# A change to a kernel

A Trainium2 kernel in raw Bass. Each change is traced through the code before it is run; then its result is given, and at the end why.

## The inputs

From the reference program:

~~~python
kernel_name = 'mk_metaformer_d1_conv_nchw256_95ed28'
~~~

The reference program's inputs, by name, type and shape:

~~~text
x: float32 [1, 256, 96, 96]
L0_conv_Wq: float32 [256, 256]
L0_conv_bq: float32 [256]
L0_conv_Wk: float32 [256, 256]
L0_conv_bk: float32 [256]
L0_conv_Wv: float32 [256, 256]
L0_conv_bv: float32 [256]
L0_ffn_attention_mask: float32 [8, 1, 1, 4096]
L0_ffn_wr: float32 [256, 1]
L0_ffn_br: float32 [1]
L0_ffn_w1: float32 [256, 1024]
L0_ffn_b1: float32 [1024]
L0_ffn_w2: float32 [1024, 256]
L0_ffn_b2: float32 [256]
~~~

## The kernel

This version passes the check below. Parts that the changes do not touch are left out, as marked.

~~~python
import concourse.bass as bass
from concourse import mybir
from contextlib import ExitStack
import numpy as np
P = 128
C = 256
HALVES = C // P
SIDE = 96
PIX = SIDE * SIDE
THIRDS = 3
COLS = PIX // THIRDS // P
STEPS = 6
TPC = COLS // STEPS
CHUNK = TPC * P
NCHUNK = THIRDS * STEPS
TILES = THIRDS * COLS
TPS = THIRDS * TPC
DVE_TILES = TPC - 1
GROUPS = 8
HID = 1024
HT = HID // P
KEEP = PIX // 2 - 1
FT = (KEEP + P - 1) // P
FSTEPS = FT // TPS
ROW = C + 4
EPS_C, EPS_T = 1e-6, 1e-5
MAGIC = float(2 ** 23)
HALF = 0.5 - 2.0 ** -15
DIGIT = 3
SHIFTS = list(range(28, 0, -DIGIT)) + [0]
CAND = 1 << DIGIT
NO_SIGN = 0x7FFFFFFF
NOSLOT = 8191
def frequencies():
    pairs = [(0, 1), (1, 0), (1, 1), (1, -1)]
    lone = [(-2, v) for v in range(-2, 2)] + [(u, -2) for u in range(-1, 2)]
    return pairs, lone
NFUN = 23
def parts_of_products(n_exact, n):
    rows = []
    for i in range(n):
        for a, b in ((0, 0), (0, 1), (1, 0), (1, 1), (0, 2), (2, 0)):
            if i >= n_exact or b == 0:
                rows.append((i, a, b))
    return rows
REAL_ROWS = parts_of_products(1, NFUN)
IMAG_ROWS = parts_of_products(0, 14)
R1 = P
R2 = len(REAL_ROWS) - P
RI = len(IMAG_ROWS)
R2_AT = 96
CF = {}
at = 0
for name, width in (("ident", P), ("sel_0", P), ("sel_1", P), ("mask_0", 3), ("mask_1", 3), ("mask_b", 3), ("part", 1), ("magic", 1)):
    CF[name] = (at, at + width)
    at += width
NCF = at
CB = {"ones": (0, P), "tri": (P, 2 * P), "iota": (2 * P, 3 * P)}
NCB = 3 * P
def layer_kernel(nc, x, wq, wv, bias, wr, br, w1, b1, w2, const_f, const_i, const_b, fwd_basis,
# ... lines 61 to 63 left out
    ALU = mybir.AluOpType
    ACT = mybir.ActivationFunctionType
    AX = mybir.AxisListType
    table = nc.dram_tensor("token_table", [PIX, ROW], f32, kind="Internal").ap()
    def by_step(ap):
        return ap.rearrange("(b p k j) n -> b k p (j n)", b=THIRDS, p=P, k=STEPS)
    x_v, out_v, table_v = by_step(x), by_step(out), by_step(table)
    ctx = ExitStack()
    with ctx:
        def sb(name, shape, dt=f32, until=ctx):
            return until.enter_context(nc.sbuf_tensor(name, shape, dt))
        def sem(name):
            return ctx.enter_context(nc.semaphore(name))
# ... lines 77 to 82 left out
        br_s = sb("br_s", [P, 1])
        b1_s = sb("b1_s", [P, HT])
        bias_f = sb("bias_f", [3, 3 * C])
        bias_s = sb("bias_s", [3, 3 * C], bf16)
# ... lines 87 to 95 left out
        junk = sb("junk", [P, 1])
        ones_t = sb("ones_t", [P, TILES])[:, :]
        unused = sb("unused", [P, TPC, C], bf16)
        idx = sb("idx", [P, FT], i32)
        idx_get = sb("idx_get", [P, THIRDS, TPC], i32)
        idx_put = sb("idx_put", [P, THIRDS, TPC], i32)
        early = ExitStack()
        rows = sb("rows", [P, THIRDS, COLS, ROW], until=early)
        vabs = sb("vabs", [P, THIRDS, STEPS, TPC * C], until=early)
        arena = sb("arena", [P, 10752], until=early)
        early.close()
        w1_hi, w1_lo = (sb(f"w1_{x}", [P, HALVES, HID], f32r) for x in ("hi", "lo"))
        w2_hi, w2_lo = (sb(f"w2_{x}", [P, HT, C], f32r) for x in ("hi", "lo"))
        raw = ExitStack()
        w1_raw = sb("w1_raw", [P, HALVES, HID], until=raw)
        w2_raw = sb("w2_raw", [P, HT, C], until=raw)
        raw.close()
        hid_hi, hid_lo = [None] * THIRDS, [None] * THIRDS
        hid_hi[2], hid_lo[2] = (sb(f"hid_{x}2", [P, HT, CHUNK], f32r) for x in ("hi", "lo"))
        got = [sb(f"got{b}", [P, TPC, ROW]) for b in range(THIRDS)]
        ln_tok = sb("ln_tok", [P, TPC, C])
        ln_hi = [sb(f"ln_hi{b}", [P, HALVES, CHUNK], f32r) for b in range(THIRDS)]
        ln_lo = [sb(f"ln_lo{b}", [P, HALVES, CHUNK], f32r) for b in range(THIRDS)]
        act_out = sb("act_out", [P, 4, CHUNK])
        res = sb("res", [P, TPC, C])
        for b in (0, 1):
            hid_hi[b], hid_lo[b] = (sb(f"hid_{x}{b}", [P, HT, CHUNK], f32r) for x in ("hi", "lo"))
        ps = ctx.enter_context(nc.psum_tensor("ps", [P, 8, 512], f32))
        def const(name):
            return cf[:, CF[name][0]:CF[name][1]]
        def constb(name):
            return cb[:, CB[name][0]:CB[name][1]]
        rows_by_step = rows[:, :, :, :].rearrange("p b (k j) n -> p b k j n", j=TPC)
        def by_tile(v):
            return v.rearrange("p (t a) -> p t a", a=1).broadcast_to([P, TILES, FT])
        def gate_of_third(b):
            g = gate[:, :, :].rearrange("p j (m b) -> p j b m", b=THIRDS)[:, :, b:b + 1, :]
            return g.broadcast_to([P, TPC, C // GROUPS, GROUPS])
        def by_channel(row_, tiles):
            return row_.rearrange("p (a c) -> p a c", a=1).broadcast_to([P, tiles, C])
        ident = const("ident")
        def words(at_, *dims, dt=f32):
            n = int(np.prod(dims))
            flat = arena[:, at_:at_ + (n if dt != bf16 else n // 2)]
            if dt != f32:
                flat = flat.bitcast(dt)
            return flat
# ... lines 143 to 226 left out
        s3_w = sem("s3_w")
        s3_wsteps = sem("s3_wsteps")
        s3_rows = sem("s3_rows")
        s3_base = sem("s3_base")
        base_out = sem("base_out")
        table_out = sem("table_out")
        s4_step = sem("s4_step")
        s4_cnt = sem("s4_cnt")
        s4_tot = sem("s4_tot")
        s4_hi = sem("s4_hi")
        s4_oht = sem("s4_oht")
        s4_hot = sem("s4_hot")
        s4_ids = sem("s4_ids")
        s4_idx = sem("s4_idx")
        w_in = sem("w_in")
        w_hi = sem("w_hi")
        w_parts = sem("w_parts")
        s5_idx = sem("s5_idx")
        got_in = [sem(f"got_in{b}") for b in range(THIRDS)]
        s5_ln = sem("s5_ln")
        s5_base = sem("s5_base")
        s5_tr = sem("s5_tr")
        s5_lnch = sem("s5_lnch")
        s5_h = sem("s5_h")
        s5_gelu = sem("s5_gelu")
        s5_hi = sem("s5_hi")
        s5_split = sem("s5_split")
        s5_y = sem("s5_y")
        s5_res = sem("s5_res")
        scat = [sem(f"scat{b}") for b in range(THIRDS)]
        N1 = 8
        N3 = 8
        block = ctx.enter_context(nc.Block())
        @block.sync
        def _(sp):
            for b in range(THIRDS):
                sp.dma_start(rows[:, b, 0:TPC, 0:C], x_v[b, 0].rearrange("p (j n) -> p j n", j=TPC)).then_inc(x_in[b], 16)
            sp.dma_start(cf[:, :], const_f).then_inc(first_in, 16)
            sp.dma_start(bias_f[:, :], bias).then_inc(first_in, 16)
            sp.dma_start(cb[:, :], const_b).then_inc(first_in, 16)
            sp.dma_start(wv_s[:, :, :], wv.rearrange("(h p) n -> p h n", p=P)).then_inc(first_in, 16)
            with sp.Fori(1, STEPS) as k:
                for b in range(THIRDS):
                    sp.wait_ge(x_in[b], 16 * k)
# ... lines 271 to 281 left out
            def store_rows(k):
                for b in range(THIRDS):
                    sp.wait_ge(s3_rows, k + 1)
                    sp.dma_start(table_v[b, bass.ds(k, 1)].rearrange("k p (j n) -> p (k j) n", j=TPC),
                                 rows[:, b, bass.ds(TPC * k, TPC), :]).then_inc(table_out, 16)
            def store_base(k):
                for b in range(THIRDS):
                    sp.wait_ge(s3_base, THIRDS * k + b + 1)
                    sp.dma_start(out_v[b, bass.ds(k, 1)].rearrange("k p n -> p k n"),
                                 vabs[:, b, bass.ds(k, 1), :]).then_inc(base_out, 16)
            def load_inv(k, b):
                sp.wait_ge(s3_ri, HALVES * (THIRDS * (k - 1) + b + 1))
                sp.dma_start(inv[b], inv_basis[b, bass.ds(k, 1)].rearrange("k p s n -> p (k s) n")).then_inc(inv_in[b], 16)
            def load_x(k, b):
                if not isinstance(k, int) or k >= 1:
                    sp.wait_ge(s3_x1, THIRDS * (k - 1) + b + 1)
                sp.dma_start(x_again[b], x_v[b, bass.ds(k, 1)].rearrange("k p n -> p (k n)")).then_inc(x_back[b], 16)
# ... lines 299 to 309 left out
            for b in range(THIRDS):
                load_x(2, b)
            with sp.Fori(4, STEPS) as k:
                load_inv(k, 0)
                load_inv(k, 1)
# ... lines 315 to 323 left out
            store_base(STEPS - 4)
            with sp.Fori(STEPS - 3, STEPS) as k:
                store_rows(k)
                store_base(k)
# ... lines 328 to 332 left out
        def _(pool):
            def scale_shift(k):
                pairs = ((1, DVE_TILES, TPC), (2, 0, TPC))
                for b, j0, j1 in pairs:
                    v = vabs[:, b, bass.ds(k, 1), j0 * C:j1 * C].rearrange("p k (j c) -> p (k j) c", c=C)
                    ins = pool.tensor_tensor(v, v, by_channel(row_scale, j1 - j0), ALU.mult)
                ins.then_inc(s2_pprod, 1)
                pool.wait_ge(s2_pprod, k + 1)
                for b, j0, j1 in pairs:
                    v = vabs[:, :, :, :].rearrange("p b k (j c) -> p b (k j) c", c=C)[:, b, bass.ds(TPC * k + j0, j1 - j0), :]
                    ins = pool.tensor_tensor(v, v, by_channel(row_shift, j1 - j0), ALU.add)
                ins.then_inc(s2_psum, 1)
            pool.wait_ge(s2_rows, 1)
            with pool.Fori(0, STEPS) as k:
                scale_shift(k)
            def gate_add(k, b):
                pool.wait_ge(s3_gate, k + 1)
                r = rows[:, b, bass.ds(TPC * k, TPC), 0:C].rearrange("p j (g m) -> p j g m", m=GROUPS)
                pool.tensor_tensor(r, r, gate_of_third(b), ALU.mult).then_inc(s3_gated, 1)
                pool.wait_ge(x_back[b], 16 * (k + 1))
                pool.wait_ge(s3_gated, THIRDS * k + b + 1)
                r = rows_by_step[:, b, bass.ds(k, 1), :, 0:C].rearrange("p k j c -> p (k j) c")
                pool.tensor_tensor(r, r, x_again[b].rearrange("p (j c) -> p j c", c=C), ALU.add).then_inc(s3_x1, 1)
            def pool_squares(k):
                for h in range(HALVES):
                    pool.wait_ge(s3_sq, HALVES * (THIRDS * k + THIRDS - 1) + h + 1)
                    pool.tensor_tensor(squares[h][:, 0, :], squares[h][:, 0, :], squares[h][:, 1, :], ALU.add).then_inc(s3_psum, 1)
# ... lines 360 to 368 left out
            for raw_w, hi, lo in ((w1_raw, w1_hi, w1_lo), (w2_raw, w2_hi, w2_lo)):
                pool.tensor_tensor(lo[:, :, :], raw_w[:, :, :], hi[:, :, :].bitcast(f32), ALU.subtract).then_inc(w_parts, 1)
            def gather(b):
                for j in range(TPC):
                    pool.indirect_dma_start(got[b][:, j, :], None, table[:, :],
                                            bass.IndirectOffsetOnAxis(idx_get[:, b, j:j + 1].bitcast(u32), 0)).then_inc(got_in[b], 16)
            def scatter(b, short=False):
                for j in range(TPC):
                    n = KEEP - P * (FT - 1) if short and j == TPC - 1 else P
                    pool.indirect_dma_start(out[:, :], bass.IndirectOffsetOnAxis(idx_put[0:n, b, j:j + 1].bitcast(u32), 0),
                                            res[0:n, j, :], None).then_inc(scat[b], 16)
            pool.wait_ge(s4_hi, 1)
            pool.tensor_tensor(oh_id[:, :, 0:FT], oh_hi, by_tile(constb("iota")[:, 0:TILES]), ALU.mult).then_inc(s4_oht, 1)
# ... lines 382 to 394 left out
            for b in range(THIRDS):
                pool.wait_ge(scat[b], 16 * TPC * FSTEPS)
        @block.scalar
        def _(act):
            def earlier(k, b, n):
                return k + (b - n) // THIRDS, (b - n) % THIRDS
            def sd1_of(k):
                act.wait_ge(s1_stats, N1 * k + 4)
                act.activation(small[:, 1, :], small[:, 0, :], ACT.Sqrt).then_inc(s1_sd, 1)
            def normalise(k, b):
                if b == 0:
                    act.wait_ge(s1_norm, k + 1)
                if not isinstance(k, int) or k >= 1:
                    act.wait_ge(s1_abs, THIRDS * (k - 1) + b + 1)
                for j in range(TPC):
                    t = TPC * b + j
                    ins = act.activation(v_tok[b][:, j, :], rows[:, b, bass.ds(TPC * k + j, 1), 0:C].rearrange("p k n -> p (k n)"),
                                         ACT.Identity, bias=small[:, 5, t:t + 1], scale=small[:, 4, t:t + 1])
                ins.then_inc(s1_vtok, 1)
            def hold_v(k, b):
                act.wait_ge(s1_tr, THIRDS * k + b + 1)
                act.activation(v_st[b], ps[:, 2 * b:2 * b + 2, :].rearrange("p a n -> p (a n)"), ACT.Copy).then_inc(s1_vst, 1)
            def keep_value(k, b):
                act.wait_ge(s1_val, 2 * (THIRDS * k + b + 1))
                act.activation(rows_by_step[:, b, bass.ds(k, 1), :, 0:C].rearrange("p k j c -> p (k j) c"),
                               ps[:, 6:8, :].rearrange("p a (j c) -> p (a j) c", c=C), ACT.Copy).then_inc(s1_out, 1)
            def stage1(k, b, new=True, held=True, kept=True, sd=True):
                if held:
                    hold_v(*earlier(k, b, 1))
                if new:
                    normalise(k, b)
                if kept:
                    keep_value(*earlier(k, b, 2))
                if sd and b == THIRDS - 1:
                    sd1_of(k + 1)
            sd1_of(0)
            for b in range(THIRDS):
                stage1(0, b, held=b >= 1, kept=b >= 2)
            with act.Fori(1, STEPS - 1) as k:
                for b in range(THIRDS):
                    stage1(k, b)
# ... lines 436 to 439 left out
            def squares_of(k, b):
                for h in range(HALVES):
                    act.wait_ge(s3_ri, HALVES * (THIRDS * k + b) + h + 1)
                    if not (isinstance(k, int) and k == 0 and b == 0):
                        act.wait_ge(s3_mag, HALVES * (THIRDS * k + b - 1) + h + 1)
                    act.activation(squares[h].rearrange("p r n -> p (r n)"), ps[:, 2 * h:2 * h + 2, :].rearrange("p a n -> p (a n)"),
                                   ACT.Square).then_inc(s3_sq, 1)
            def roots_of(k, b):
                for h in range(HALVES):
                    if b < THIRDS - 1:
                        act.wait_ge(s3_sum, HALVES * ((THIRDS - 1) * k + b) + h + 1)
                    else:
                        act.wait_ge(s3_psum, HALVES * k + h + 1)
                    if h == 0 and (not isinstance(k, int) or k >= 1):
                        act.wait_ge(s3_q, 2 * (THIRDS * (k - 1) + b + 1))
                    act.activation(mag[b][:, h * CHUNK:(h + 1) * CHUNK], squares[h][:, 0, :], ACT.Sqrt).then_inc(s3_mag, 1)
            def sd_of(k):
                act.wait_ge(s3_stats, N3 * k + 4)
                act.activation(small[:, 1, :], small[:, 0, :], ACT.Sqrt).then_inc(s3_sd, 1)
            def base_of(k, b):
                act.wait_ge(s3_tail, k + 1)
                for j in range(TPC):
                    r = rows[:, b, bass.ds(TPC * k + j, 1), :].rearrange("p k n -> p (k n)")
                    ins = act.activation(vabs[:, b, bass.ds(k, 1), j * C:(j + 1) * C].rearrange("p k n -> p (k n)"), r[:, 0:C],
                                         ACT.Identity, bias=r[:, C + 1:C + 2], scale=r[:, C + 2:C + 3])
                ins.then_inc(s3_base, 1)
            def stage3(k, query=True, base=True, base_last=True, ahead=True):
                for b in range(THIRDS):
                    if query:
# ... lines 469 to 472 left out
                            squares_of(k + 1, 0)
                    if base and b == 1:
                        sd_of(k - 2)
                    if base_last and b < THIRDS - 1:
                        base_of(k - 3, b + 1)
                    if base and b == THIRDS - 1:
                        base_of(k - 2, 0)
            squares_of(0, 0)
            stage3(0, base=False, base_last=False)
            stage3(1, base=False, base_last=False)
            stage3(2, base_last=False)
            with act.Fori(3, STEPS - 1) as k:
                stage3(k)
            stage3(STEPS - 1, ahead=False)
            stage3(STEPS, query=False)
            stage3(STEPS + 1, query=False)
            for b in range(1, THIRDS):
                base_of(STEPS - 1, b)
            act.wait_ge(w_in, 32)
            act.activation(w1_hi[:, :, :], w1_raw[:, :, :], ACT.Copy).then_inc(w_hi, 1)
            act.activation(w2_hi[:, :, :], w2_raw[:, :, :], ACT.Copy).then_inc(w_hi, 1)
            def gelu(f, b):
                for t in range(HT):
                    n = HT * (THIRDS * f + b) + t
                    act.wait_ge(s5_h, n + 1)
                    if not isinstance(n, int) or n >= 4:
                        act.wait_ge(s5_split, n - 3)
                    act.activation(act_out[:, t % 4, :], ps[:, 2 + (HT * b + t) % 3, :], ACT.Gelu_apprx_tanh,
                                   bias=b1_s[:, t:t + 1]).then_inc(s5_gelu, 1)
            act.wait_ge(s4_idx, 1)
            for b in range(THIRDS):
                gelu(0, b)
            with act.Fori(1, FSTEPS) as f:
                for b in range(THIRDS):
                    gelu(f, b)
        @block.vector
        def _(dve):
            def moments(k, eps, steps, per):
                n = per * k
                dve.wait_ge(steps, n + 1)
                even, odd = stats[:, :, 1:3], stats[:, :, 4:6]
                dve.tensor_tensor(small[:, 8, :], even[:, :, 0], odd[:, :, 0], ALU.add)
                dve.tensor_tensor(small[:, 9, :], even[:, :, 0], odd[:, :, 0], ALU.subtract)
                dve.tensor_tensor(small[:, 10, :], even[:, :, 1], odd[:, :, 1], ALU.add).then_inc(steps, 1)
                dve.wait_ge(steps, n + 2)
                dve.tensor_scalar(mean, small[:, 8, :], 0.5, None, ALU.mult)
                dve.scalar_tensor_tensor(small[:, 11, :], small[:, 9, :], 0.25, small[:, 9, :], ALU.mult, ALU.mult)
                dve.tensor_scalar(small[:, 12, :], small[:, 10, :], 1.0 / C, eps, ALU.mult, ALU.add).then_inc(steps, 1)
                dve.wait_ge(steps, n + 3)
                dve.tensor_tensor(small[:, 0, :], small[:, 11, :], small[:, 12, :], ALU.add).then_inc(steps, 1)
            def rstd(k, steps, per, sd):
                n = per * k + 4
                dve.wait_ge(sd, k + 1)
                dve.reciprocal(small[:, 2, :], small[:, 1, :]).then_inc(steps, 1)
                dve.wait_ge(steps, n + 1)
                dve.tensor_tensor(small[:, 3, :], small[:, 2, :], small[:, 2, :], ALU.mult).then_inc(steps, 1)
# ... lines 529 to 533 left out
            splits = [0]
            def split(signal, dst, src, masks, r, p, m):
                def step(*ins):
                    splits[0] += 1
                    ins[-1].then_inc(signal, 1)
                    dve.wait_ge(signal, splits[0])
                step(dve.tensor_copy(p[0], src))
                step(dve.tensor_tensor(r[0], src, p[0], ALU.subtract))
                step(dve.tensor_copy(p[1], r[0]))
                step(dve.tensor_tensor(r[1], r[0], p[1], ALU.subtract))
                step(dve.tensor_copy(p[2], r[1]))
                each = list(enumerate(masks))
# ... lines 546 to 551 left out
            def statistics1(k, b):
                dve.wait_ge(x_in[b], 16 * (k + 1))
                for j in range(TPC):
                    ins = dve.bn_stats(stats[:, TPC * b + j, :], rows[:, b, bass.ds(TPC * k + j, 1), 0:C].rearrange("p k n -> p (k n)"))
                if b == THIRDS - 1:
                    ins.then_inc(s1_stats, 1)
            def norm(k):
                rstd(k, s1_stats, N1, s1_sd)
                dve.scalar_tensor_tensor(small[:, 5, :], mean, -1.0, small[:, 4, :], ALU.mult, ALU.mult).then_inc(s1_norm, 1)
            def extremes(k, b):
                c = THIRDS * k + b
                v = vabs[:, b, bass.ds(k, 1), :].rearrange("p k n -> p (k n)")
                dve.wait_ge(s1_vtok, c + 1)
                dve.tensor_single_scalar(v.bitcast(i32), v_tok[b].rearrange("p j c -> p (j c)").bitcast(i32), NO_SIGN, ALU.bitwise_and).then_inc(s1_abs, 1)
                dve.wait_ge(s1_abs, c + 1)
                dve.wait_ge(s1_mm, c + 1)
                dve.tensor_tensor(a_max, a_max, v, ALU.max)
                dve.tensor_tensor(a_min, a_min, v, ALU.min).then_inc(s1_mm, 1)
            def stage1(k, ahead=True):
                for b in range(THIRDS):
                    if ahead:
                        statistics1(k + 1, b)
                    if ahead and b == THIRDS - 1:
                        moments(k + 1, EPS_C, s1_stats, N1)
                    if ahead and b == THIRDS - 1:
                        dve.wait_ge(s1_vtok, THIRDS * (k + 1))
                        norm(k + 1)
                    extremes(k, b)
# ... lines 580 to 583 left out
            dve.wait_ge(first_in, 16 * 4)
            one = [[v.rearrange("p (a n) -> p a n", a=1) for v in vs] for vs in ((bias_s[:, :], bias_f[:, :]), resid_b, part_b, picked_b)]
            split(bias_parts, *one[0], [const("mask_b")[0:3, :]], *one[1:])
            with dve.Fori(0, STEPS - 1) as k:
                stage1(k)
            stage1(STEPS - 1, ahead=False)
# ... lines 590 to 598 left out
            dve.wait_ge(s1_ext, n + 1)
            dve.tensor_tensor(fin[:, 2, :], fin[:, 0, :], fin[:, 1, :], ALU.subtract).then_inc(s1_ext, 1)
            dve.wait_ge(s1_ext, n + 2)
            dve.reciprocal(fin[:, 5, :], fin[:, 2, :]).then_inc(s1_ext, 1)
# ... lines 603 to 640 left out
            def add_squares(k, b):
                for h in range(HALVES):
                    dve.wait_ge(s3_sq, HALVES * (THIRDS * k + b) + h + 1)
                    dve.tensor_tensor(squares[h][:, 0, :], squares[h][:, 0, :], squares[h][:, 1, :], ALU.add).then_inc(s3_sum, 1)
            def query_max(k, b):
                for jj in range(2):
                    dve.wait_ge(s3_q, 2 * (THIRDS * k + b) + jj + 1)
                    dve.tensor_reduce(qmax[:, 2 * jj:2 * jj + 2, :, b], ps[:, (6 if b == 1 else 4) + jj, :].rearrange("p (j g m) -> p j m g", j=2, m=GROUPS),
                                      AX.X, ALU.max).then_inc(s3_qmax, 1)
            def gate_of(k):
                dve.wait_ge(s3_qmax, 2 * THIRDS * (k + 1))
                if not isinstance(k, int) or k >= 1:
                    dve.wait_ge(s3_gated, THIRDS * k)
                dve.tensor_reduce(qm[:, :, :], qmax[:, :, :, :].rearrange("p j m b -> p j (m b)").rearrange("p j (a r) -> p j r a", a=THIRDS),
                                  AX.X, ALU.max).then_inc(s3_qsteps, 1)
                dve.wait_ge(s3_qsteps, k + 1)
                for a in range(THIRDS):
                    ins = dve.tensor_scalar(gate[:, :, a * GROUPS:(a + 1) * GROUPS], qm[:, :, :], 1.0, None, ALU.add)
                ins.then_inc(s3_gate, 1)
            def row(k, b, j):
                return rows[:, b, bass.ds(TPC * k + j, 1), :].rearrange("p k n -> p (k n)")
            def statistics(k, b):
                if isinstance(k, int) and k == STEPS - 1 and b == THIRDS - 1:
                    dve.wait_ge(s3_dx1, 1)
                else:
                    dve.wait_ge(s3_x1, THIRDS * k + b + 1)
                for j in range(TPC):
                    ins = dve.bn_stats(stats[:, TPC * b + j, :], row(k, b, j)[:, 0:C])
                if b == THIRDS - 1:
                    ins.then_inc(s3_stats, 1)
            def by_third(v):
                return v.rearrange("p (b j) -> p b j", b=THIRDS)
            def tails(k):
                rstd(k, s3_stats, N3, s3_sd)
                tail = rows[:, :, bass.ds(TPC * k, TPC), C:ROW]
                dve.tensor_copy(tail[:, :, :, 0], by_third(small[:, 4, :]))
                dve.scalar_tensor_tensor(tail[:, :, :, 1], by_third(mean), -1.0, by_third(small[:, 4, :]), ALU.mult, ALU.mult)
                dve.tensor_scalar(tail[:, :, :, 2], by_third(small[:, 4, :]), 1.0, None, ALU.add).then_inc(s3_tail, 1)
# ... lines 679 to 689 left out
            def gate_add_last():
                k, b = STEPS - 1, THIRDS - 1
                dve.wait_ge(s3_gate, STEPS)
                r = rows[:, b, TPC * k:TPC * (k + 1), 0:C]
                r4 = r.rearrange("p j (g m) -> p j g m", m=GROUPS)
                dve.tensor_tensor(r4, r4, gate_of_third(b), ALU.mult).then_inc(s3_dgated, 1)
                dve.wait_ge(x_back[b], 16 * STEPS)
                dve.wait_ge(s3_dgated, 1)
                dve.tensor_tensor(r, r, x_again[b].rearrange("p (j c) -> p j c", c=C), ALU.add).then_inc(s3_dx1, 1)
            def router(k):
                dve.wait_ge(s3_w, THIRDS * (k + 1))
                dve.tensor_tensor(small[:, 13, :], small[:, 7, :], small[:, 4, :], ALU.mult).then_inc(s3_wsteps, 1)
                dve.wait_ge(s3_wsteps, k + 1)
                dve.tensor_scalar(rows[:, :, bass.ds(TPC * k, TPC), C + 3], by_third(small[:, 13, :]), br_s[:, 0:1], None, ALU.add)
                dve.tensor_scalar(w_all[:, :].rearrange("p (b t) -> p b t", b=THIRDS)[:, :, bass.ds(TPC * k, TPC)], by_third(small[:, 13, :]),
                                  br_s[:, 0:1], None, ALU.add).then_inc(s3_rows, 1)
            def stage3(k, query=True, value=True, weigh=True, ahead=True):
                if not query and value:
                    statistics(k - 2, THIRDS - 1)
# ... lines 709 to 733 left out
            stage3(1, weigh=False)
            with dve.Fori(2, STEPS - 1) as k:
                stage3(k)
            stage3(STEPS - 1, ahead=False)
# ... lines 738 to 740 left out
            def link(ins):
                count[0] += 1
                ins.then_inc(s4_step, 1)
                dve.wait_ge(s4_step, count[0])
            totals = [0]
            def total(width):
                totals[0] += 1
                dve.wait_ge(s4_tot, totals[0])
                return ps[:, 0, 0:width]
# ... lines 750 to 758 left out
            for r in range(len(SHIFTS)):
                c = cand[r % 2].bitcast(f32)
                link(dve.tensor_tensor(cmp_t, u_w.rearrange("p (a t) -> p a t", a=1).broadcast_to([P, CAND, TILES]),
                                       c.rearrange("p (j a) -> p j a", a=1).broadcast_to([P, CAND, TILES]), ALU.is_ge))
                with nc.allow_low_precision(reason="a partition's count is at most 72, exact in bfloat16"):
                    dve.tensor_reduce(cnt_b, cmp_t, AX.X, ALU.add).then_inc(s4_cnt, 1)
                link(dve.tensor_scalar(passed, total(CAND), target, -1.0, ALU.is_ge, ALU.mult))
# ... lines 766 to 799 left out
            dve.wait_ge(s4_hi, 1)
            dve.tensor_scalar(oh_id[:, :, FT:2 * FT], oh_hi, const("part"), None, ALU.mult)
            for t in range(TILES):
                ins = dve.tensor_scalar(oh_lo[:, t, :], constb("iota"), lo_f[:, t:t + 1], None, ALU.is_equal)
                if t % TPS == TPS - 1:
                    ins.then_inc(s4_hot, 1)
            dve.wait_ge(s4_ids, 1)
            dve.tensor_copy(id_t, ps[:, 1, 0:FT])
            link(dve.tensor_copy(id_p, ps[:, 1, FT:2 * FT]))
            thirds = float(COLS * (P - 1))
            dve.tensor_scalar(id_1, id_t, float(COLS), thirds, ALU.is_ge, ALU.mult)
            dve.tensor_scalar(id_2, id_t, float(2 * COLS), thirds, ALU.is_ge, ALU.mult)
            link(dve.scalar_tensor_tensor(id_3, id_p, float(COLS), id_t, ALU.mult, ALU.add))
            link(dve.tensor_tensor(id_1, id_1, id_2, ALU.add))
            dve.tensor_tensor(idx[:, :], id_1, id_3, ALU.add).then_inc(s4_idx, 1)
            def later(f, b, n):
                return f + (b + n) // THIRDS, (b + n) % THIRDS
            def rows_in(f, b):
                c = THIRDS * f + b
                dve.wait_ge(got_in[b], 16 * TPC * (f + 1))
                if not isinstance(c, int) or c >= 1:
                    dve.wait_ge(s5_tr, c)
                for j in range(TPC):
                    ins = dve.tensor_scalar(ln_tok[:, j, :], got[b][:, j, 0:C], got[b][:, j, C:C + 1], got[b][:, j, C + 1:C + 2], ALU.mult, ALU.add)
                ins.then_inc(s5_ln, 1)
            def unrouted(f, b):
                dve.wait_ge(s5_ln, THIRDS * f + b + 1)
                for j in range(TPC):
                    ins = dve.tensor_scalar(got[b][:, j, 0:C], got[b][:, j, 0:C], got[b][:, j, C + 2:C + 3], got[b][:, j, C + 1:C + 2], ALU.mult, ALU.add)
                ins.then_inc(s5_base, 1)
            def channels(f, b):
                c = THIRDS * f + b
                dve.wait_ge(s5_tr, c + 1)
                dve.tensor_copy(ln_hi[b][:, :, :], ps[:, 0:2, :]).then_inc(s5_lnch, 1)
                dve.wait_ge(s5_lnch, 2 * c + 1)
                dve.tensor_tensor(ln_lo[b][:, :, :], ps[:, 0:2, :], ln_hi[b][:, :, :].bitcast(f32), ALU.subtract).then_inc(s5_lnch, 1)
            def splits(f, b, ts):
                n0 = HT * (THIRDS * f + b)
                for t in ts:
                    dve.wait_ge(s5_gelu, n0 + t + 1)
                    dve.tensor_copy(hid_hi[b][:, t, :], act_out[:, t % 4, :]).then_inc(s5_hi, 1)
                    dve.wait_ge(s5_hi, n0 + t + 1)
                    dve.tensor_tensor(hid_lo[b][:, t, :], act_out[:, t % 4, :], hid_hi[b][:, t, :].bitcast(f32), ALU.subtract).then_inc(s5_split, 1)
            def place_idx(f, b, ahead=True):
                if not isinstance(f, int) or f >= 1:
                    dve.wait_ge(scat[b], 16 * TPC * f)
                ins = dve.tensor_copy(idx_put[:, b, :], idx[:, bass.ds(TPS * f + TPC * b, TPC)])
                if ahead:
                    ins = dve.tensor_copy(idx_get[:, b, :], idx[:, bass.ds(TPS * (f + 1) + TPC * b, TPC)])
                ins.then_inc(s5_idx, 1)
            def result(f, b):
                c = THIRDS * f + b
                dve.wait_ge(s5_base, c + 1)
                pf, pb = later(f, b, -1)
                if not isinstance(c, int) or c >= 1:
                    dve.wait_ge(scat[pb], 16 * TPC * (pf + 1))
                for jj in range(2):
                    dve.wait_ge(s5_y, 2 * c + jj + 1)
                    for j in (2 * jj, 2 * jj + 1):
                        ins = dve.scalar_tensor_tensor(res[:, j, :], ps[:, 5 + jj, (j % 2) * C:(j % 2 + 1) * C], got[b][:, j, C + 3:C + 4],
                                                       got[b][:, j, 0:C], ALU.mult, ALU.add)
                    ins.then_inc(s5_res, 1)
            def stage5(f, b, one=True, two=True):
                if one:
                    splits(*later(f, b, 1), range(0, 4))
                if two:
                    rows_in(*later(f, b, 2))
                if one:
                    splits(*later(f, b, 1), range(4, HT))
                if two:
                    channels(*later(f, b, 2))
                    unrouted(*later(f, b, 2))
                place_idx(f, b, ahead=not isinstance(f, int) or f < FSTEPS - 1)
                result(f, b)
            dve.wait_ge(s4_idx, 1)
            dve.wait_ge(table_out, 16 * NCHUNK)
            dve.wait_ge(base_out, 16 * NCHUNK)
            dve.tensor_copy(idx_get[:, :, :].rearrange("p b j -> p (b j)"), idx[:, 0:TPS]).then_inc(s5_idx, 1)
            rows_in(0, 0)
            channels(0, 0)
            rows_in(0, 1)
            unrouted(0, 0)
            splits(0, 0, range(0, 4))
            channels(0, 1)
            unrouted(0, 1)
            splits(0, 0, range(4, HT))
            for b in range(THIRDS):
                stage5(0, b)
            with dve.Fori(1, FSTEPS - 1) as f:
                for b in range(THIRDS):
                    stage5(f, b)
            for b in range(THIRDS):
                stage5(FSTEPS - 1, b, one=b + 1 < THIRDS, two=b + 2 < THIRDS)
        @block.tensor
        def _(pe):
            def product(k, b, lhs, banks, w, bias_i, ready, done, used):
                for jj in range(2):
                    for j in (2 * jj, 2 * jj + 1):
                        o = ps[:, banks[jj], (j % 2) * C:(j % 2 + 1) * C]
                        if j % 2 == 0:
                            used(jj)
                        pe.matmul(o, constb("ones")[0:3, :], bias_s[:, bias_i * C:(bias_i + 1) * C], start=True, stop=False)
                        for h in range(HALVES):
                            if jj == 0 and j == 0:
                                ready(h)
                            ins = pe.matmul(o, lhs[:, h * CHUNK + j * P:h * CHUNK + (j + 1) * P], w[:, h, :], start=False, stop=h == HALVES - 1)
                    ins.then_inc(done, 1)
            def later(k, b, n):
                return k + (b + n) // THIRDS, (b + n) % THIRDS
            def transpose1(k, b):
                pe.wait_ge(s1_vtok, THIRDS * k + b + 1)
                if not isinstance(k, int) or k >= 1:
                    pe.wait_ge(s1_vst, THIRDS * (k - 1) + b + 1)
                for h in range(HALVES):
                    for j in range(TPC):
                        ins = pe.transpose(ps[:, 2 * b + h, j * P:(j + 1) * P], v_tok[b][:, j, h * P:(h + 1) * P], ident)
                ins.then_inc(s1_tr, 1)
            def value(k, b):
                product(k, b, v_st[b], (6, 7), wv_s, 1, lambda h: pe.wait_ge(s1_vst, THIRDS * k + b + 1), s1_val,
                        lambda jj: None if isinstance(k, int) and k == 0 and b == 0 else pe.wait_ge(s1_out, THIRDS * k + b))
            def stage1(k):
                for b in range(THIRDS):
                    transpose1(*later(k, b, 1))
                    value(k, b)
# ... lines 924 to 926 left out
            stage1(0)
            with pe.Fori(1, STEPS - 1) as k:
                stage1(k)
            transpose1(STEPS - 1, 1)
# ... lines 931 to 933 left out
            for i, a in enumerate((a_max, a_min)):
                for h in range(HALVES):
                    n = HALVES * i + h
                    ins = pe.transpose(ps[:, 1, n * P:(n + 1) * P], a[:, h * P:(h + 1) * P], ident)
            ins.then_inc(s1_extt, 1)
            pe.wait_ge(s1_scale, 1)
            for i in range(2 * HALVES):
                ins = pe.transpose(ps[:, 0, i * P:(i + 1) * P], fin_wide[:, i, :], ident)
            ins.then_inc(s1_rows, 1)
            for b in range(1, THIRDS):
                value(STEPS - 1, b)
            def fourier(k, b, first=False, last=False):
                pe.wait_ge(s2_q, THIRDS * k + b + 1)
                for j in range(TPC):
                    ins = pe.matmul(ps[0:3 * NFUN, 5, 0:C], fwd[:, bass.ds(COLS * b + TPC * k + j, 1), :].rearrange("p k m -> p (k m)"),
                                    q_tok[b][:, j * C:(j + 1) * C], start=first and j == 0, stop=last and j == TPC - 1)
                ins.then_inc(s2_dft, 1)
            pe.wait_ge(fwd_in, 16)
            for b in range(THIRDS):
                fourier(0, b, first=b == 0)
            with pe.Fori(1, STEPS - 1) as k:
                for b in range(THIRDS):
                    fourier(k, b)
# ... lines 957 to 959 left out
            for i in range(2):
                pe.matmul(ps[:, i, 0:C], const(f"sel_{i}")[0:3 * NFUN, :], sums, start=True, stop=True).then_inc(s2_coef, 1)
            pe.wait_ge(s2_done, 1)
            def invert(k, b):
                pe.wait_ge(inv_in[b], 16 * (k + 1))
                for h in range(HALVES):
                    if not (isinstance(k, int) and k == 0 and b == 0):
                        pe.wait_ge(s3_sq, HALVES * (THIRDS * k + b - 1) + h + 1)
                    cs = slice(h * P, (h + 1) * P)
                    pe.matmul(ps[:, 2 * h, :], coef[:, 0, cs], inv[b][:, 0, :], start=True, stop=False)
                    pe.matmul(ps[:, 2 * h, :], coef[R2_AT:R2_AT + R2, 1, cs], inv[b][R2_AT:R2_AT + R2, 1, :], start=False, stop=True)
                    pe.matmul(ps[:, 2 * h + 1, :], coef[0:RI, 1, cs], inv[b][0:RI, 1, :], start=True, stop=True).then_inc(s3_ri, 1)
            def query(k, b):
                c = THIRDS * k + b
                last = (c - 1, c - 3, c - 2)[b]
                def used(jj):
                    if not isinstance(k, int) or last >= 0:
                        pe.wait_ge(s3_qmax, 2 * last + jj + 1)
                product(k, b, mag[b], (6, 7) if b == 1 else (4, 5), wq_s, 0, lambda h: pe.wait_ge(s3_mag, HALVES * c + h + 1), s3_q, used)
            def stage3(k, ahead=True):
                for b in range(THIRDS):
                    if b + 1 < THIRDS:
                        invert(k, b + 1)
                    elif ahead:
                        invert(k + 1, 0)
                    query(k, b)
            pe.wait_ge(consts_in, 16 * 5)
            invert(0, 0)
            stage3(0)
            with pe.Fori(1, STEPS - 1) as k:
                stage3(k)
            stage3(STEPS - 1, ahead=False)
            n_rounds = len(SHIFTS)
            for i in range(n_rounds + 3):
                pe.wait_ge(s4_cnt, i + 1)
                width = 1 if i == 0 else CAND if i <= n_rounds else 4
                prefixes = i > n_rounds
                ins = pe.matmul(ps[:, 0, 0:width], constb("ones"), cnt_b[:, 0:width], start=True, stop=True)
                if prefixes:
                    ins = pe.matmul(ps[:, 0, 4:8], constb("tri"), cnt_b[:, 0:4], start=True, stop=True)
                ins.then_inc(s4_tot, 1)
            pe.wait_ge(s4_oht, 1)
            for t in range(TILES):
                if t % TPS == 0:
                    pe.wait_ge(s4_hot, t // TPS + 1)
                ins = pe.matmul(ps[:, 1, 0:2 * FT], oh_lo[:, t, :], oh_id[:, t, :], start=t == 0, stop=t == TILES - 1)
            ins.then_inc(s4_ids, 1)
            def transpose5(f, b):
                c = THIRDS * f + b
                pe.wait_ge(s5_ln, c + 1)
                if not isinstance(c, int) or c >= 1:
                    pe.wait_ge(s5_lnch, 2 * c)
                for h in range(HALVES):
                    for j in range(TPC):
                        ins = pe.transpose(ps[:, h, j * P:(j + 1) * P], ln_tok[:, j, h * P:(h + 1) * P], ident)
                ins.then_inc(s5_tr, 1)
            def hidden(f, b):
                c = THIRDS * f + b
                pe.wait_ge(s5_lnch, 2 * (c + 1))
                for t in range(HT):
                    n = HT * c + t
                    if not isinstance(n, int) or n >= 3:
                        pe.wait_ge(s5_gelu, n - 2)
                    o = ps[:, 2 + (HT * b + t) % 3, :]
                    ws = slice(t * P, (t + 1) * P)
                    products = [(w, x, h) for h in range(HALVES) for w, x in ((w1_hi, ln_hi), (w1_hi, ln_lo), (w1_lo, ln_hi))]
                    for i, (w, x, h) in enumerate(products):
                        ins = pe.matmul(o, w[:, h, ws], x[b][:, h, :], start=i == 0, stop=i == len(products) - 1)
                    ins.then_inc(s5_h, 1)
            def second(f, b):
                c = THIRDS * f + b
                pe.wait_ge(s5_split, HT * (c + 1))
                for jj in range(2):
                    if not isinstance(c, int) or c >= 1:
                        pe.wait_ge(s5_res, 2 * (c - 1) + jj + 1)
                    for j in (2 * jj, 2 * jj + 1):
                        o = ps[:, 5 + jj, (j % 2) * C:(j % 2 + 1) * C]
                        pe.matmul(o, constb("ones")[0:3, :], bias_s[:, 2 * C:3 * C], start=True, stop=False)
                        for t in range(HT):
                            js = slice(j * P, (j + 1) * P)
                            for x, w in ((hid_hi, w2_hi), (hid_hi, w2_lo), (hid_lo, w2_hi)):
                                last = t == HT - 1 and x is hid_lo
                                ins = pe.matmul(o, x[b][:, t, js], w[:, t, :], start=False, stop=last)
                    ins.then_inc(s5_y, 1)
            def stage5(f, b, one=True, two=True):
                if one:
                    hidden(*later(f, b, 1))
                if two:
                    transpose5(*later(f, b, 2))
                second(f, b)
            transpose5(0, 0)
            pe.wait_ge(w_parts, 2)
            hidden(0, 0)
            transpose5(0, 1)
            for b in range(THIRDS):
                stage5(0, b)
            with pe.Fori(1, FSTEPS - 1) as f:
                for b in range(THIRDS):
                    stage5(f, b)
            for b in range(THIRDS):
                stage5(FSTEPS - 1, b, one=b + 1 < THIRDS, two=b + 2 < THIRDS)
def bases():
    bf = mybir.dt.np(mybir.dt.bfloat16)
    pairs, lone = frequencies()
    pix = np.arange(PIX)
    y, x = pix // SIDE, pix % SIDE
    funs = [np.ones(PIX)]
    for u, v in pairs + lone:
        turn = 2 * np.pi * ((u * y + v * x) % SIDE) / SIDE
        funs += [np.cos(turn), np.sin(turn)]
    funs = np.stack(funs)
    def parts(a):
        out_, rest = [], a.astype(np.float64)
        for _ in range(3):
            p_ = rest.astype(bf)
            out_.append(p_)
            rest = rest - p_.astype(np.float64)
        return out_
# ... lines 1078 to 1088 left out
    def put(name, rows_, cols, val):
        const[rows_, CF[name][0] + cols] = val
    for p_ in range(P):
        put("ident", p_, p_, 1.0)
    n = float(PIX)
    for r, (i, a, _) in enumerate(REAL_ROWS):
        name, col = ("sel_0", r) if r < P else ("sel_1", R2_AT + r - P)
        mask = "mask_0" if r < P else "mask_1"
        w = (2.0 if 0 < i < n0 else 1.0) / n
        for part_ in range(3):
            put(name, part_ * NFUN + i, col, w)
        put(mask, col, a, 1.0)
        if r >= P:
            inv[:, :, col, 1] = flat[REAL_ROWS[r][2], i]
    for r, (i, a, _) in enumerate(IMAG_ROWS):
        src, w = (i - 1, 1.0 / n) if i % 2 else (i + 1, -1.0 / n)
        for part_ in range(3):
            put("sel_1", part_ * NFUN + n0 + src, r, w)
        put("mask_1", r, a, 1.0)
    for part_ in range(3):
        put("mask_b", part_, part_, 1.0)
    const[:, CF["part"][0]] = np.arange(P)
    const[:, CF["magic"][0]] = -MAGIC
    digits = np.zeros((P, len(SHIFTS), CAND), np.int32)
    for r, s in enumerate(SHIFTS):
        digits[:, r, :] = [(j << s) if (s or j < 2) else 0 for j in range(CAND)]
    cb = np.zeros((P, NCB), np.float32)
    cb[:, 0:P] = 1.0
# ... lines 1117 to 1119 left out
def kernel(**inputs):
    import numpy as _np
    import concourse.bacc as _bacc
    from concourse import mybir as _mybir
    from concourse.bass_utils import run_bass_kernel_spmd as _run
    a = {k: _np.asarray(v) for k, v in inputs.items()}
    fwd, inv, const, digits, cb = bases()
    arrays = {
# ... lines 1128 to 1133 left out
        "w1": a["L0_ffn_w1"],
        "b1": a["L0_ffn_b1"].reshape(HT, P).T,
        "w2": a["L0_ffn_w2"],
        "const_f": const, "const_i": digits, "const_b": cb, "fwd_basis": fwd, "inv_basis": inv,
# ... lines 1138 to 1140 left out
    for name, arr in arrays.items():
        arr = _np.ascontiguousarray(arr)
        feeds["in_" + name] = arr
        args.append(nc.dram_tensor("in_" + name, arr.shape, _mybir.dt.from_np(arr.dtype), kind="ExternalInput").ap())
    args.append(nc.dram_tensor("out_tokens", (PIX, C), _mybir.dt.float32, kind="ExternalOutput").ap())
    layer_kernel(nc, *args)
    r = _run(nc, [feeds], core_ids=[0])
    got = r.results[0]["out_tokens"]
    return _np.ascontiguousarray(got.T).reshape(1, C, SIDE, SIDE)
~~~

## The check

Each version is built for the chip and then run in the instruction-level simulator with its race detector on. The run must end, and the outputs must be finite and agree with the reference within bounds. A version can fail by a data race, a semaphore race, a deadlock, NaN or inf, wrong values, a read of memory that it has not written, or a refusal by the build. The simulator fills memory that was never written with NaN and refuses most reads of bytes that still belong to an earlier tile.

## Change 1, to the kernel above

~~~diff
--- before.py
+++ after.py
@@ -114,6 +114,8 @@
         hid_hi[2], hid_lo[2] = (sb(f"hid_{x}2", [P, HT, CHUNK], f32r) for x in ("hi", "lo"))
         got = [sb(f"got{b}", [P, TPC, ROW]) for b in range(THIRDS)]
         ln_tok = sb("ln_tok", [P, TPC, C])
+        lnt_hi, lnt_lo = (sb(f"lnt_{x}", [P, TPC, C], f32r) for x in ("hi", "lo"))
+        ident_r = sb("ident_r", [P, P], f32r)
         ln_hi = [sb(f"ln_hi{b}", [P, HALVES, CHUNK], f32r) for b in range(THIRDS)]
         ln_lo = [sb(f"ln_lo{b}", [P, HALVES, CHUNK], f32r) for b in range(THIRDS)]
         act_out = sb("act_out", [P, 4, CHUNK])
@@ -245,8 +247,12 @@
         got_in = [sem(f"got_in{b}") for b in range(THIRDS)]
         s5_ln = sem("s5_ln")
         s5_base = sem("s5_base")
+        ident_in = sem("ident_in")
+        s5_lnhi = sem("s5_lnhi")
+        s5_lnlo = sem("s5_lnlo")
         s5_tr = sem("s5_tr")
-        s5_lnch = sem("s5_lnch")
+        s5_chhi = sem("s5_chhi")
+        s5_chlo = sem("s5_chlo")
         s5_h = sem("s5_h")
         s5_gelu = sem("s5_gelu")
         s5_hi = sem("s5_hi")
@@ -491,20 +497,47 @@
             act.wait_ge(w_in, 32)
             act.activation(w1_hi[:, :, :], w1_raw[:, :, :], ACT.Copy).then_inc(w_hi, 1)
             act.activation(w2_hi[:, :, :], w2_raw[:, :, :], ACT.Copy).then_inc(w_hi, 1)
-            def gelu(f, b):
-                for t in range(HT):
+            def gelu(f, b, ts):
+                for t in ts:
                     n = HT * (THIRDS * f + b) + t
                     act.wait_ge(s5_h, n + 1)
                     if not isinstance(n, int) or n >= 4:
                         act.wait_ge(s5_split, n - 3)
-                    act.activation(act_out[:, t % 4, :], ps[:, 2 + (HT * b + t) % 3, :], ACT.Gelu_apprx_tanh,
+                    act.activation(act_out[:, t % 4, :], ps[:, 2 + t % 2, :], ACT.Gelu_apprx_tanh,
                                    bias=b1_s[:, t:t + 1]).then_inc(s5_gelu, 1)
+            def high(f, b):
+                c = THIRDS * f + b
+                act.wait_ge(s5_ln, c + 1)
+                if not isinstance(c, int) or c >= 1:
+                    act.wait_ge(s5_tr, 2 * c - 1)
+                act.activation(lnt_hi[:, :, :], ln_tok[:, :, :], ACT.Copy).then_inc(s5_lnhi, 1)
+            def channels_low(f, b):
+                c = THIRDS * f + b
+                act.wait_ge(s5_tr, 2 * (c + 1))
+                act.activation(ln_lo[b][:, :, :], ps[:, 6:8, :], ACT.Copy).then_inc(s5_chlo, 1)
+            def stage5(f, b, one=True, two=True):
+                if one:
+                    gelu(*earlier(f, b, -1), range(0, 4))
+                if two:
+                    high(*earlier(f, b, -2))
+                if one:
+                    gelu(*earlier(f, b, -1), range(4, HT))
+                if two:
+                    channels_low(*earlier(f, b, -2))
             act.wait_ge(s4_idx, 1)
-            for b in range(THIRDS):
-                gelu(0, b)
-            with act.Fori(1, FSTEPS) as f:
-                for b in range(THIRDS):
-                    gelu(f, b)
+            high(0, 0)
+            channels_low(0, 0)
+            high(0, 1)
+            gelu(0, 0, range(0, 4))
+            channels_low(0, 1)
+            gelu(0, 0, range(4, HT))
+            for b in range(THIRDS):
+                stage5(0, b)
+            with act.Fori(1, FSTEPS - 1) as f:
+                for b in range(THIRDS):
+                    stage5(f, b)
+            for b in range(THIRDS):
+                stage5(FSTEPS - 1, b, one=b + 1 < THIRDS, two=b + 2 < THIRDS)
         @block.vector
         def _(dve):
             def moments(k, eps, steps, per):
@@ -818,10 +851,12 @@
                 c = THIRDS * f + b
                 dve.wait_ge(got_in[b], 16 * TPC * (f + 1))
                 if not isinstance(c, int) or c >= 1:
-                    dve.wait_ge(s5_tr, c)
+                    dve.wait_ge(s5_tr, 2 * c)
                 for j in range(TPC):
                     ins = dve.tensor_scalar(ln_tok[:, j, :], got[b][:, j, 0:C], got[b][:, j, C:C + 1], got[b][:, j, C + 1:C + 2], ALU.mult, ALU.add)
                 ins.then_inc(s5_ln, 1)
+                dve.wait_ge(s5_lnhi, c + 1)
+                dve.tensor_tensor(lnt_lo[:, :, :], ln_tok[:, :, :], lnt_hi[:, :, :].bitcast(f32), ALU.subtract).then_inc(s5_lnlo, 1)
             def unrouted(f, b):
                 dve.wait_ge(s5_ln, THIRDS * f + b + 1)
                 for j in range(TPC):
@@ -829,10 +864,8 @@
                 ins.then_inc(s5_base, 1)
             def channels(f, b):
                 c = THIRDS * f + b
-                dve.wait_ge(s5_tr, c + 1)
-                dve.tensor_copy(ln_hi[b][:, :, :], ps[:, 0:2, :]).then_inc(s5_lnch, 1)
-                dve.wait_ge(s5_lnch, 2 * c + 1)
-                dve.tensor_tensor(ln_lo[b][:, :, :], ps[:, 0:2, :], ln_hi[b][:, :, :].bitcast(f32), ALU.subtract).then_inc(s5_lnch, 1)
+                dve.wait_ge(s5_tr, 2 * c + 1)
+                dve.tensor_copy(ln_hi[b][:, :, :], ps[:, 0:2, :]).then_inc(s5_chhi, 1)
             def splits(f, b, ts):
                 n0 = HT * (THIRDS * f + b)
                 for t in ts:
@@ -856,7 +889,7 @@
                 for jj in range(2):
                     dve.wait_ge(s5_y, 2 * c + jj + 1)
                     for j in (2 * jj, 2 * jj + 1):
-                        ins = dve.scalar_tensor_tensor(res[:, j, :], ps[:, 5 + jj, (j % 2) * C:(j % 2 + 1) * C], got[b][:, j, C + 3:C + 4],
+                        ins = dve.scalar_tensor_tensor(res[:, j, :], ps[:, 4 + jj, (j % 2) * C:(j % 2 + 1) * C], got[b][:, j, C + 3:C + 4],
                                                        got[b][:, j, 0:C], ALU.mult, ALU.add)
                     ins.then_inc(s5_res, 1)
             def stage5(f, b, one=True, two=True):
@@ -874,6 +907,7 @@
             dve.wait_ge(s4_idx, 1)
             dve.wait_ge(table_out, 16 * NCHUNK)
             dve.wait_ge(base_out, 16 * NCHUNK)
+            dve.tensor_copy(ident_r[:, :], ident).then_inc(ident_in, 1)
             dve.tensor_copy(idx_get[:, :, :].rearrange("p b j -> p (b j)"), idx[:, 0:TPS]).then_inc(s5_idx, 1)
             rows_in(0, 0)
             channels(0, 0)
@@ -1006,21 +1040,23 @@
             ins.then_inc(s4_ids, 1)
             def transpose5(f, b):
                 c = THIRDS * f + b
-                pe.wait_ge(s5_ln, c + 1)
-                if not isinstance(c, int) or c >= 1:
-                    pe.wait_ge(s5_lnch, 2 * c)
-                for h in range(HALVES):
-                    for j in range(TPC):
-                        ins = pe.transpose(ps[:, h, j * P:(j + 1) * P], ln_tok[:, j, h * P:(h + 1) * P], ident)
-                ins.then_inc(s5_tr, 1)
+                for part_, src, ready, used, bank in ((0, lnt_hi, s5_lnhi, s5_chhi, 0), (1, lnt_lo, s5_lnlo, s5_chlo, 6)):
+                    pe.wait_ge(ready, c + 1)
+                    if not isinstance(c, int) or c >= 1:
+                        pe.wait_ge(used, c)
+                    for h in range(HALVES):
+                        for j in range(TPC):
+                            ins = pe.transpose(ps[:, bank + h, j * P:(j + 1) * P].bitcast(f32r), src[:, j, h * P:(h + 1) * P], ident_r[:, :])
+                    ins.then_inc(s5_tr, 1)
             def hidden(f, b):
                 c = THIRDS * f + b
-                pe.wait_ge(s5_lnch, 2 * (c + 1))
+                pe.wait_ge(s5_chhi, c + 1)
+                pe.wait_ge(s5_chlo, c + 1)
                 for t in range(HT):
                     n = HT * c + t
-                    if not isinstance(n, int) or n >= 3:
-                        pe.wait_ge(s5_gelu, n - 2)
-                    o = ps[:, 2 + (HT * b + t) % 3, :]
+                    if not isinstance(n, int) or n >= 2:
+                        pe.wait_ge(s5_gelu, n - 1)
+                    o = ps[:, 2 + t % 2, :]
                     ws = slice(t * P, (t + 1) * P)
                     products = [(w, x, h) for h in range(HALVES) for w, x in ((w1_hi, ln_hi), (w1_hi, ln_lo), (w1_lo, ln_hi))]
                     for i, (w, x, h) in enumerate(products):
@@ -1033,7 +1069,7 @@
                     if not isinstance(c, int) or c >= 1:
                         pe.wait_ge(s5_res, 2 * (c - 1) + jj + 1)
                     for j in (2 * jj, 2 * jj + 1):
-                        o = ps[:, 5 + jj, (j % 2) * C:(j % 2 + 1) * C]
+                        o = ps[:, 4 + jj, (j % 2) * C:(j % 2 + 1) * C]
                         pe.matmul(o, constb("ones")[0:3, :], bias_s[:, 2 * C:3 * C], start=True, stop=False)
                         for t in range(HT):
                             js = slice(j * P, (j + 1) * P)
@@ -1047,6 +1083,7 @@
                 if two:
                     transpose5(*later(f, b, 2))
                 second(f, b)
+            pe.wait_ge(ident_in, 1)
             transpose5(0, 0)
             pe.wait_ge(w_parts, 2)
             hidden(0, 0)
~~~

### Trace

1. The diff, hunk by hunk.
   - Buffers: adds `lnt_hi`, `lnt_lo` ([P, 4, 256] f32r) and `ident_r` ([P, 128] f32r) after `ln_tok`.
   - Semaphores: adds `ident_in`, `s5_lnhi`, `s5_lnlo`, `s5_chhi`, `s5_chlo`; drops `s5_lnch`.
   - ScalarE: `gelu` takes a range and reads bank `2 + t % 2`. `high` writes `lnt_hi`, and `channels_low` copies banks 6:8 to `ln_lo`. A new prologue and `stage5` replace the gelu loop.
   - VectorE: `rows_in` waits `s5_tr` 2c and adds the subtraction into `lnt_lo`. `channels` keeps only the high copy. `result` reads banks 4 and 5. `ident_r` is copied before the first gather index.
   - TensorE: `transpose5` runs twice, into banks 0 and 1, then 6 and 7, with two `s5_tr` increments. `hidden` uses banks 2 and 3. `second` uses banks 4 and 5. A wait on `ident_in` is added.

2. Space and aliasing. The additions are 4096 + 4096 + 512 = 8704 bytes per partition.
   - The late group was 184512 bytes and becomes 193216. The early group (`rows` 74880, `vabs` 73728, `arena` 43008) is 191616.
   - The peak therefore grows by 1600 bytes. The lasting buffers are partly left out, so the total cannot be formed.
   - The new buffers lie at 82112 to 90816 of the shared span, inside the old `vabs`. `ident_r` is written by VectorE after `dve.wait_ge(base_out, 16 * NCHUNK)`.
   - `lnt_hi` is written after `act.wait_ge(s5_ln, c + 1)`, and the first `s5_ln` comes after that same VectorE wait. The stores of `vabs` have landed by then.

3. Operand rules for the new transposes. Are source, identity and output consistent?
   - `lnt_hi` is written by an activation with f32r output, `lnt_lo` and `ident_r` by VectorE with f32r output, and the PSUM output is bitcast to f32r. All are four bytes wide.
   - The Trainium skill says a transpose writes PSUM in the input dtype uncast, which this matches.
   - Each bank gets four disjoint 128-column blocks that accumulate nothing. The operands fit.

4. Buffer reuse around `ln_tok`. Can the next chunk overwrite a part still being read?
   - For c=1, `rows_in` waits `s5_tr` >= 2, so both transposes of chunk 0 are done and `lnt_lo` is free.
   - The ScalarE read of `ln_tok` for chunk 0 ended before VectorE passed `dve.wait_ge(s5_lnhi, c + 1)` with c=0. The subtraction is behind `s5_lnlo`, which those low transposes needed.
   - `high` for c=1 waits `s5_ln` >= 2, which VectorE raises after the subtraction of chunk 0, and `s5_tr` >= 1, the high transposes of chunk 0, so `lnt_hi` is free. In a middle trip, c=20, the values are 40 and 39, the same relation.

5. Hidden banks. `hidden` at n waits `s5_gelu` >= n-1, so gelu n-2 is complete. HT is 8, an even number, so n and t have the same parity and gelu n-2 read the same bank. No matmul enters a bank still being read. Banks 6 and 7 last held query results of the gating stage, which VectorE read long before `ident_in`.

6. Can the prologues meet? The four orders have to be put side by side.
   - TensorE: `transpose5(0, 0)`, `w_parts`, `hidden(0, 0)`, `transpose5(0, 1)`, then the stages.
   - ScalarE: `high(0, 0)`, `channels_low(0, 0)`, `high(0, 1)`, `gelu(0, 0, range(0, 4))`, `channels_low(0, 1)`, `gelu(0, 0, range(4, HT))`.
   - VectorE: `rows_in(0, 0)`, `channels(0, 0)`, `rows_in(0, 1)`, `unrouted(0, 0)`, `splits(0, 0, range(0, 4))`, `channels(0, 1)`.

7. First values.
   - `rows_in(0, 0)` gives `s5_ln` 1, `high(0, 0)` gives `s5_lnhi` 1, and the subtraction gives `s5_lnlo` 1.
   - `transpose5(0, 0)` raises `s5_tr` to 1 and then 2.
   - `channels(0, 0)` gives `s5_chhi` 1, and `channels_low(0, 0)` waits 2 and gives `s5_chlo` 1.
   - `rows_in(0, 1)` passes `s5_tr` 2 and raises `s5_ln` to 2. `high(0, 1)` passes 2 and 1 and raises `s5_lnhi` to 2. `hidden(0, 0)` may start.

8. `hidden(0, 0)` against `gelu`, t by t.
   - t=0 and 1 need nothing more. t=2, 3, 4 and 5 need `s5_gelu` 1, 2, 3 and 4.
   - ScalarE supplies exactly those four from `range(0, 4)`; n below 4 waits for no split. So `s5_gelu` reaches 4 and `s5_h` reaches 6.
   - t=6 runs `pe.wait_ge(s5_gelu, n - 1)` with n=6, so it needs 5, which is the gelu of t=4.

9. Does ScalarE get to that gelu?
   - Its next call is `channels_low(0, 1)`, with c=1: `act.wait_ge(s5_tr, 2 * (c + 1))` needs 4, while `s5_tr` stands at 2.
   - The only increments of `s5_tr` are in `transpose5`, two per call. The next call is `transpose5(0, 1)`, placed after `hidden(0, 0)` on the same TensorE stream.
   - TensorE is held at t=6 and cannot reach it. The Trainium skill lets only weight loads move ahead of matmuls, so nothing reorders the stream past this wait.
   - ScalarE waits for TensorE and TensorE waits for ScalarE. Only ScalarE increments `s5_gelu`. The cycle is closed on every schedule.

10. Could VectorE break it? It finishes `splits(0, 0, range(0, 4))` and then waits in `channels(0, 1)` for `s5_tr` >= 3, so it is held as well. In the older order only VectorE waited there. ScalarE could run gelu 4 to 7 on the four finished splits, and TensorE got through `hidden(0, 0)`.

11. Is the steady state affected? In `stage5` ScalarE runs all eight gelus before `channels_low`, and `high` needs only `s5_ln` of the chunk two ahead, so that order does not repeat the cycle. It is never reached.

12. Weighing. The unlisted part of the space total leaves some doubt over the build. The printed waits give a circular wait in the first chunk of the last stage, certain and independent of timing. The forecast is a hang, with TensorE at `s5_gelu` >= 5 and ScalarE at `s5_tr` >= 4.

Verdict before the run: it deadlocks (chance of passing: 2 in 100).

### Result

The version deadlocked.

~~~text
DeadlockException: Deadlock detected!
simulate(): machine quiescent with 42 timeline(s) still parked — deadlock:
  core 0 I-1700: parked on SemWait { wait: SyncWait { sync_type: semaphore, id: 180, ant_name: Some("s5_tr"), wait_mode: sem_ge_imm, wait_value: Some(4), wait_reg: None }, receive_overhead_ns: 8 }
  core 0 I-3245: parked on SemWait { wait: SyncWait { sync_type: semaphore, id: 180, ant_name: Some("s5_tr"), wait_mode: sem_ge_imm, wait_value: Some(3), wait_reg: None }, receive_overhead_ns: 7 }
[cut]
~~~

## Trying a fix

Step 9 found it: the parked `s5_tr` value 4 is ScalarE's `channels_low(0, 1)`, and 3 is VectorE's `channels(0, 1)` of step 10. The message is cut before any `s5_gelu` line. ScalarE must issue `gelu(0, 0, range(4, HT))` before that wait.

~~~diff
--- before.py
+++ after.py
@@ -530,6 +530,6 @@
             high(0, 1)
             gelu(0, 0, range(0, 4))
+            gelu(0, 0, range(4, HT))
             channels_low(0, 1)
-            gelu(0, 0, range(4, HT))
             for b in range(THIRDS):
                 stage5(0, b)
~~~

Gelus 4 to 7 need `s5_split` 1 to 4, which `splits(0, 0, range(0, 4))` supplies before VectorE waits. `hidden(0, 0)` then ends, and `transpose5(0, 1)` raises `s5_tr` to 4. Later stages already use this order. No count or buffer changes, and `s5_chlo` still reaches 2 before `hidden(0, 1)`. The remaining risk is a fault the hang hid, in the f32r transposes' values or in the never-reached last stage. Chance of passing: 90 in 100.

The patched version passed the check.

The run confirms that the reordered prologue ends with right values; the patched version was not run on a chip. The patch cures the cycle. "ScalarE must issue" is false: TensorE could instead run `transpose5(0, 1)` before `hidden(0, 0)`, untested. "the never-reached last stage" is false: the hang was inside its prologue.

## Why change 1 failed

The deciding rule comes from the code: each engine takes its own stream in order, so a wait is met only by increments placed before any wait that depends on it. Before the change ScalarE did not wait on `s5_tr`, so this cycle could not pass through it.

A chip would hang too. The semaphores are the kernel's own, and the Trainium skill names an unsatisfiable set of semaphore waits as a cause of hangs. That was not run.

The trace in hindsight. The forecast was right. Steps 8 and 9 decided it.

Step 4 is false in "In a middle trip, c=20": `FSTEPS` is 36 // 12 = 3, so c runs only from 0 to 8. At c=4 the values are 8 and 7, the same relation, so its conclusion holds. Step 6 speaks of "The four orders" but lists three; Pool's is missing, and the cycle does not need it. Step 11 is false in "`high` needs only `s5_ln`": from c=1 it also waits `s5_tr` >= 2c - 1, so the chunk c=2 needs 3. `transpose5(0, 1)` gives that before `hidden(0, 1)`, so the conclusion stands.

Step 2 left the space total open because some lasting buffers are not printed. The build reached simulation, which settles that doubt. The failing run left open whether the later loop ends, but the patched version keeps that order and ended.

To carry over. When a stage moves onto another engine's in-order stream, write out each engine's prologue and check that every wait's increments come before any wait that depends on it. Recount how far a partial range of calls raises the semaphore against the highest value the other engine needs.
